# A change to a kernel

A Trainium2 kernel in raw Bass. Each change is traced through the code before it is run; then its result is given, and at the end why.

## The inputs

From the reference program:

~~~python
kernel_name = 'mk_lm_tower_d1_tok_ids256_r4_a6d926'
~~~

The reference program's inputs, by name, type and shape:

~~~text
x: int32 [8, 512]
mask_BSS_b0_1: bool [8, 512, 512]
fside_BSS_rel_dist: float32 [8, 512, 512]
L0_tok_atom_embed: float32 [100, 64]
L0_tok_neighbor_embed: float32 [100, 64]
L0_tok_w_rd: float32 [64]
L0_tok_w1: float32 [128, 64]
L0_tok_b1: float32 [64]
L0_tok_gamma: float32 [64]
L0_tok_beta: float32 [64]
L0_tok_w2: float32 [64, 64]
L0_tok_b2: float32 [64]
L0_attn_Wq_comp: float32 [64, 64]
L0_attn_Wkv_comp: float32 [64, 64]
L0_attn_Wqc: float32 [64, 48]
L0_attn_Wqr: float32 [64, 16]
L0_attn_Wkc: float32 [64, 48]
L0_attn_Wkr: float32 [64, 16]
L0_attn_Wv: float32 [64, 64]
L0_ffn_Wq_pk: float32 [64, 512]
L0_ffn_pk_keys: float32 [2, 64, 8, 32]
L0_ffn_Wq: float32 [64, 512]
L0_ffn_keys_table: float32 [32768, 64]
L0_ffn_values_table: float32 [32768, 64]
L0_ffn_Wo: float32 [512, 64]
~~~

## The kernel

This version passes the check below. Parts that the changes do not touch are left out, as marked.

~~~python
import concourse.bass as bass
from concourse import mybir
from contextlib import ExitStack
F32 = mybir.dt.float32
BF16 = mybir.dt.bfloat16
U32 = mybir.dt.uint32
U8 = mybir.dt.uint8
ALU = mybir.AluOpType
ACT = mybir.ActivationFunctionType
AX = mybir.AxisListType
P = 128
NB, T, D = 8, 512, 64
NT = T // P
H = 8
DH = 2
GH = H - DH
NK = 64
TOPK = 16
LANES = 2 * H
SLOTS = 4
EPS = 1e-5
LOW = -3.0e38
# ... lines 23 to 31 stand in the diff
        self.uses, self.at = {}, {}
        self.full_sem, self.free_sem, self.banks = full, free, banks
        for step, bank in plan:
            self.at[step] = (bank, self.uses.get(bank, 0))
            self.uses[bank] = self.uses.get(bank, 0) + 1
    def bank(self, step):
        return self.banks[self.at[step][0]]
    def full(self, step):
        return self.full_sem[self.at[step][0]]
    def free(self, step):
        return self.free_sem[self.at[step][0]]
    def wait_full(self, eng, b, step):
        bank, n = self.at[step]
        eng.wait_ge(self.full_sem[bank], b * self.uses[bank] + n + 1)
    def wait_free(self, eng, b, step):
        bank, n = self.at[step]
        eng.wait_ge(self.free_sem[bank], b * self.uses[bank] + n + 1)
    def wait_room(self, eng, b, step):
        bank, n = self.at[step]
        if n:
            eng.wait_ge(self.free_sem[bank], b * self.uses[bank] + n)
# ... lines 53 to 87 stand in the diff
def tower(nc, d, out):
    ctx = ExitStack()
    with ctx:
        def sb(name, shape, dt=F32):
            return ctx.enter_context(nc.sbuf_tensor(name, shape, dt))
        def sem(name):
            return ctx.enter_context(nc.semaphore(name))
# ... lines 95 to 102 left out
        rel = sb("rel", [P, NT, T])
        adj = sb("adj", [P, NT, T], U8)
        emb = sb("emb", [P, NT, 2 * D])
        wide = sb("wide", [P, NT, T])
# ... lines 107 to 111 left out
        hid = sb("hid", [P, NT, D])
        sq = sb("sq", [P, NT, D])
        gate = sb("gate", [P, NT, D])
        stat = sb("stat", [P, 4, NT])
        tok = sb("tok", [P, NT, D])
        lnT = sb("lnT", [D, T])
        actT = lnT[:, :]
        qT = sb("qT", [D, T])
        kT = sb("kT", [D, T])
        val = sb("val", [P, NT, D])
        sim = sb("sim", [P, NT, LANES * NK])
        prob = [sb(f"prob{i}", [P, T]) for i in range(2)]
        ropeA, ropeB = prob[0][0:D, :], prob[1][0:D, :]
# ... lines 125 to 131 stand in the diff
        cand = sb("cand", [P, H, NC])
        candi = sb("candi", [P, H, NC])
        fin = sb("fin", [P, H, TOPK])
# ... lines 135 to 137 left out
        fsum = sb("fsum", [P, 2, H])
        ident16 = sb("ident16", [P, P], BF16)
        spread = sb("spread", [P, NCHUNK, P], BF16)
# ... lines 141 to 163 stand in the diff
        names = ["T", "M", "S0", "S1", "O", "L", "D", "A"]
        banks = {n: ctx.enter_context(nc.psum_tensor(n, [P, 512], F32)) for n in names}
        front = Phase(FRONT, {n: sem("front_full_" + n) for n in names[:5]},
                      {n: sem("front_free_" + n) for n in names[:5]}, banks)
        back = Phase(BACK, {n: sem("back_full_" + n) for n in names[:5]},
# ... lines 169 to 176 stand in the diff
        blocks_in = [sem(f"blocks_in{i}") for i in range(RING)]
        block_used = sem("block_used")
        weights_in, rel_in, adj_in, ids_in = sem("weights_in"), sem("rel_in"), sem("adj_in"), sem("ids_in")
        emb_in = sem("emb_in")
# ... lines 181 to 185 left out
        qk_ready = sem("qk_ready")
        front_max, front_norm = sem("front_max"), sem("front_norm")
        back_max, back_norm = sem("back_max"), sem("back_norm")
        fin_ready, fin_exp = sem("fin_ready"), sem("fin_exp")
# ... lines 190 to 199 stand in the diff
        block = ctx.enter_context(nc.Block())
        order = ["ident", "noteye"] + [n for n in w if n not in ("ident", "noteye")]
# ... lines 202 to 208 left out
        def is_last(c):
# ... lines 210 to 226 stand in the diff
                one = bass.ds(b, 1)
                sp.dma_start(out[one, :, :].rearrange("b (t p) n -> p (b t) n", p=P), y[:, :, :]).then_inc(y_out, 16)
# ... lines 229 to 250 left out
        def _(pool):
            def gather_embeddings(b):
                pool.wait_ge(ids_in, b * 16 + 16)
                if not is_first(b):
                    front.wait_full(pool, b - 1, "nbr")
                    front.wait_full(pool, b - 1, "emb")
                hold(pool, pool_holds)
                for t in range(NT):
# ... lines 259 to 264 stand in the diff
                    pool.wait_ge(slot_free, c * TILES + g + 1)
                    hold(pool, pool_holds)
                    at = (h - DH) * TOPK
                    for s in range(TOPK):
                        pool.indirect_dma_start(rows[:, g % SLOTS, s, :], None, d["table"],
# ... lines 270 to 276 stand in the diff
        def _(pe):
            mm = nc.tensor.matmul
            def transposes(ph, b, step, parts, width):
                ph.wait_room(pe, b, step)
                if width < P:
                    hold(pe, pe_holds)
# ... lines 283 to 289 stand in the diff
                        ph.wait_free(pe, b, f"k{h}")
                    step = f"S{h},{i}"
                    ph.wait_room(pe, b, step)
# ... lines 293 to 307 left out
                for n, (h, i) in enumerate(order):
                    if i == 0 and h:
                        output(h - 1)
                    if n + 1 < len(order):
# ... lines 312 to 351 stand in the diff
                    hold(pe, pe_holds)
                    mm(front.bank(step)[0:D, :], w[lhs][lo:lo + D, :], compT[lo:lo + D, :], start=True, stop=True).then_inc(front.full(step), 1)
                front.wait_room(pe, b, "v")
                hold(pe, pe_holds)
# ... lines 356 to 375 stand in the diff
                    for s in range(2):
                        front.wait_room(pe, b, f"sim{t},{s}")
                        for g in range(2):
                            m = 2 * s + g
# ... lines 380 to 389 stand in the diff
                    back.wait_room(pe, c, f"{what}{h}")
                    if what == "q":
                        hold(pe, pe_holds)
                        mm(back.bank(f"q{h}")[0:D, :], w["wq"][:, h * D:(h + 1) * D], lnT_cur[:, :], start=True, stop=True).then_inc(back.full(f"q{h}"), 1)
                        return
                    if is_last(c) and h >= DH:
                        pe.wait_ge(slot_free, c * TILES + (h - DH + 1) * NT + SLOTS)
# ... lines 397 to 429 stand in the diff
                    v = n - 2
# ... lines 431 to 434 left out
                    if n < DH * NCHUNK:
                        dense.wait_room(pe, c, f"L{hd},{m}")
                        for i in range(3):
                            last = mm(dense.bank(f"L{hd},{m}")[:, :], spread[:, m, :], parts[i][:, hd, :], start=(i == 0), stop=(i == 2))
# ... lines 439 to 453 left out
                    if n < DH * NCHUNK:
                        dense.wait_room(pe, c, f"D{hd},{m}")
                        mm(dense.bank(f"D{hd},{m}")[:, :], spread[:, m, :], stairT[:, hd, :], start=True, stop=True).then_inc(dense.full(f"D{hd},{m}"), 1)
# ... lines 457 to 471 stand in the diff
        def _(act):
            fn = nc.scalar.activation
            def copy(ph, b, step, dst, src, scale=1.0):
                ph.wait_full(act, b, step)
                fn(dst, src, ACT.Copy, scale=scale).then_inc(ph.free(step), 1)
            def rstd(b, n):
                act.wait_ge(var_ready, b * 3 + n + 1)
# ... lines 479 to 485 stand in the diff
                    if n >= 2:
                        ph.wait_full(act, b, "P%d,%d" % order[n - 2])
                    act.wait_ge(norm_max, b * len(order) + n + 1)
                    m = (i + 1) * P
# ... lines 490 to 498 stand in the diff
                exps(0)
                yield
                for n, (h, i) in enumerate(order):
# ... lines 502 to 509 left out
                    copy(ph, b, step, probT[:, 0:i + 1, i * P:(i + 1) * P],
# ... lines 511 to 558 stand in the diff
                    v = n - 2
                    headed = v > 0 and v % NCHUNK == 0
                    done = v // NCHUNK - 1
                    if headed:
                        copy(dense, c, f"acc{done}", kvT[:, :], dense.bank(f"acc{done}")[:, :])
                    if n < DH * NCHUNK:
                        if n >= 3:
                            act.wait_ge(block_used, c * DH * NCHUNK + n - 2)
                        dense.wait_full(act, c, f"L{hd},{m}")
                        fn(dprob[n % 3][:, :], dense.bank(f"L{hd},{m}")[:, :], ACT.Exp).then_inc(dense.free(f"L{hd},{m}"), 1)
                    if headed:
                        dense.wait_full(act, c, f"kv{done}")
                        if not is_first(c):
                            act.wait_ge(kv_ready, c)
                        for t in range(NT):
                            last = fn(kv[:, t, done, :], dense.bank(f"kv{done}")[:, t * P:(t + 1) * P], ACT.Copy, scale=inv[:, t, done:done + 1])
                        last.then_inc(dense.free(f"kv{done}"), 1)
                    yield
            def keep_kv(c):
                act.wait_ge(slot_free, c * TILES + TILES + SLOTS)
                dense.wait_free(act, c, f"kv{DH - 1}")
                if not is_first(c):
                    back.wait_full(act, c - 1, "out")
# ... lines 582 to 607 stand in the diff
            V = nc.vector
            steps = [0]
            def mark(ins):
                steps[0] += 1
                ins.then_inc(vec, 1)
                return steps[0]
            def wait(n):
                dve.wait_ge(vec, n)
            def done(ins):
                wait(mark(ins))
# ... lines 618 to 628 left out
            def normalise(b, n, src, dst):
                done(V.tensor_reduce(stat[:, 0, :], src, AX.X, ALU.add))
                done(V.tensor_scalar(stat[:, 0, :], stat[:, 0, :], 1.0 / D, None, ALU.mult))
                done(V.tensor_tensor(dst, src, over(stat[:, 0, :], D), ALU.subtract))
# ... lines 633 to 638 stand in the diff
                def maxima(n):
                    h, i = order[n]
                    step = f"S{h},{i}"
                    S = ph.bank(step)
# ... lines 643 to 648 left out
                for n, (h, i) in enumerate(order):
# ... lines 650 to 653 left out
                    ph.wait_free(dve, b, f"S{h},{i}")
                    j = i % 2
# ... lines 656 to 661 stand in the diff
                for t in range(NT):
                    own = rel[:, t, t * P:(t + 1) * P]
                    n = mark(V.tensor_tensor(own, own, w["noteye"][:, :], ALU.mult))
                wait(n)
# ... lines 666 to 693 stand in the diff
                    V.tensor_tensor(ropeA[:, :], front.bank(a)[0:D, :], w[cos][:, :], ALU.mult).then_inc(front.free(a), 1)
                    front.wait_full(dve, b, s)
                    V.tensor_tensor(ropeB[:, :], front.bank(s)[0:D, :], w[sin][:, :], ALU.mult).then_inc(front.free(s), 1)
                    front.wait_free(dve, b, a)
                    front.wait_free(dve, b, s)
                    if dst is qT:
# ... lines 700 to 721 stand in the diff
                def index8(lanes, src, vals, inds, lo, m):
# ... lines 723 to 733 left out
                S, B, I = (lambda r: sim[:, t, r * NK:(r + 1) * NK]), (lambda r: best[:, r, :]), (lambda r: besti[:, r, :])
# ... lines 735 to 779 left out
                for hd in range(DH):
                    for a in range(TOPK):
                        mark(V.tensor_scalar(hots[hd][:, a, 0:NK], w["key_iota"][:, 0:NK], bestf[:, hd, a:a + 1], stair[:, hd, a:a + 1],
                                             ALU.is_equal, ALU.mult))
                        last = V.tensor_scalar(hots[hd][:, a, NK:P], w["key_iota"][:, NK:P], bestf[:, H + hd, a:a + 1], float(TOPK - a),
                                               ALU.is_equal, ALU.mult)
# ... lines 786 to 794 stand in the diff
                    done(V.tensor_tensor(lane, lane, candi[:, h:h + 2, :].unsqueeze(2).to_broadcast([P, 2, TOPK, NC]), ALU.mult))
                    done(V.tensor_reduce(bestf[:, h:h + 2, :].rearrange("p h s -> p (h s)"), hot[:, :, :], AX.X, ALU.add))
# ... lines 797 to 816 stand in the diff
                        hd, m = divmod(n - 1, NCHUNK)
                        at = dprob[(n - 1) % 3]
                        dense.wait_full(dve, c, f"D{hd},{m}")
                        dense.wait_free(dve, c, f"L{hd},{m}")
                        V.scalar_tensor_tensor(at[:, :], dense.bank(f"D{hd},{m}")[:, :], float(TOPK) + 0.5, at[:, :],
                                               ALU.is_gt, ALU.mult).then_inc(dense.free(f"D{hd},{m}"), 1)
                    yield 0
            def combine(c, g, between):
# ... lines 825 to 830 left out
                between()
# ... lines 832 to 838 stand in the diff
                else:
                    yield from attend(back, c, H, back_max, back_norm)
# ... lines 841 to 851 stand in the diff
                    if need[0] is not None and g >= need[0]:
                        need[0] = next(others, None)
                for g in range(TILES):
                    def between():
                        for _ in range(pace(g)):
                            step(g)
                    combine(c, g, between)
                while need[0] is not None:
                    step(TILES)
                section_end()
            def run(*parts):
                for part in parts:
                    yield 0
# ... lines 865 to 881 stand in the diff
            mark(V.tensor_copy(ident16[:, :], w["ident"][:, :]))
            wide_spread = spread[:, :, :].rearrange("p m (j i) -> p (m j) i", i=NK)
            mark(V.tensor_copy(wide_spread[0:NK, :, :], w["ident"][0:NK, 0:NK].unsqueeze(1).to_broadcast([NK, NK, NK])))
            mark(V.tensor_copy(wide_spread[NK:P, :, :], over(w["ident"][NK:P, NK:P], NK)))
# ... lines 886 to 911 left out
    keys = np.zeros((4, P, 4, NK), f)
# ... lines 913 to 942 left out
~~~

## The check

Each version is built for the chip and then run in the instruction-level simulator with its race detector on. The run must end, and the outputs must be finite and agree with the reference within bounds. A version can fail by a data race, a semaphore race, a deadlock, NaN or inf, wrong values, a read of memory that it has not written, or a refusal by the build. The simulator fills memory that was never written with NaN and refuses most reads of bytes that still belong to an earlier tile. The race detector takes semaphore waits and drains, with what follows from them, as order. Queue order serves between TensorE's matmuls and transposes, except in the row-tile case below; on another engine it does not order a compute instruction's write after an earlier compute instruction's read, whatever the distance. It also counts as data races, when nothing orders them, two engines on one PSUM bank and 32-partition quadrant, reads included; two matmuls from different row tiles of one tiling mode into one bank and quadrant; and two Pool instructions in which different Q7 cores both read or both write the same 16 partitions, the cores being counted from each operand's start partition. A wait on an engine's compute instruction covers its earlier compute instructions. Most reads of SBUF or PSUM bytes last written under another tensor's name are refused, padding included.

## Change 1, to the kernel above

~~~diff
--- before.py
+++ after.py
@@ -23,9 +23,14 @@
 STAIR = [(0, 1, 16), (1, 1, 8), (2, 2, 5), (4, 4, 3), (8, 8, 1)]
 NCHUNK = NK * NK // P
 GROUP = 4
-RING = 4
+RING = 2
+HOTS_AT = 5
+TOP_STEPS = HOTS_AT + DH + GH // 2 + 1
+FRONT_DENSE = (1, 2)
+BACK_TOPS = (3, 2)
 PACE_LAST = 9
-PACE = [9, 9, 9, 6]
+PACE_FIRST = 7
+PACE = [9, 9, 9, 9]
 NC = sum(na * nb for _, na, nb in STAIR)
 class Phase:
     def __init__(self, plan, full, free, banks):
@@ -53,35 +58,37 @@
     def wait_all_free(self, eng, b):
         for bank, k in self.uses.items():
             eng.wait_ge(self.free_sem[bank], b * k + k)
-def attention_plan(heads, projected):
-    plan = []
-    for h in range(heads):
-        if projected:
-            plan += [(f"q{h}", "M"), (f"k{h}", "M")]
+def attention_plan():
+    plan = [("q0", "M"), ("k0", "M")]
+    for h in range(H):
         plan += [(f"S{h},{i}", f"S{i % 2}") for i in range(NT)]
         plan += [(f"P{h},{i}", "T") for i in range(NT)]
-        plan += [(f"o{h}", "O")]
+        if h + 1 < H:
+            plan += [(f"q{h + 1}", "M"), (f"k{h + 1}", "M")]
+        plan += [(f"o{h}", "M")]
     return plan
 FRONT = ([("rel0", "T"), ("rel1", "M"), ("rel2", "S0"), ("rel3", "S1"),
-          ("nbr", "O"), ("emb", "T"), ("h", "M"), ("silu", "T"), ("tok", "O"), ("ln1", "T"),
+          ("emb", "T"), ("nbr", "O"), ("h", "M"), ("silu", "T"), ("tok", "O"), ("ln1", "T"),
           ("comp", "M"), ("qA", "S0"), ("qB", "S1"), ("kA", "O"), ("kB", "M"), ("v", "T")]
-         + attention_plan(1, False) + [("att", "M"), ("ln2", "T")]
+         + [(f"S0,{i}", f"S{i % 2}") for i in range(NT)] + [(f"P0,{i}", "T") for i in range(NT)]
+         + [("o0", "O"), ("att", "M"), ("ln2", "T")]
          + [(f"qpk{m}", bank) for m, bank in enumerate(["M", "S0", "S1", "O"])]
          + [(f"sim{t},{s}", ["T", "M", "S0", "S1", "O"][(2 * t + s) % 5]) for t in range(NT) for s in range(2)])
-BACK = attention_plan(H, True) + [("out", "M")]
+BACK = attention_plan() + [("out", "O")]
 DENSE = [use for d in range(DH) for use in
          [(f"{x}{d},{m}", x) for m in range(NCHUNK) for x in ("L", "D")] + [(f"acc{d}", "A"), (f"kv{d}", "A")]]
-RANKS = [("stair0", "T"), ("log0", "M"), ("stair1", "S0"), ("log1", "S1")]
-def merge(a, b):
+RANKS = [("stair0", "L"), ("stair1", "D")] + [(f"log{t}", "A") for t in range(NT)]
+def merge(a, b, na=1, nb=1):
     ends = object()
-    turn, other = [a, next(a)], [b, next(b)]
-    while turn is not None:
-        yield turn[1]
-        turn[1] = next(turn[0], ends)
-        if turn[1] is ends:
-            turn, other = other, None
-        elif other is not None:
-            turn, other = other, turn
+    parts = [[a, next(a), na], [b, next(b), nb]]
+    while parts:
+        for part in list(parts):
+            for _ in range(part[2]):
+                yield part[1]
+                part[1] = next(part[0], ends)
+                if part[1] is ends:
+                    parts.remove(part)
+                    break
 def drain(steps):
     for _ in steps:
         pass
@@ -125,7 +132,7 @@
         negmax = sb("negmax", [P, 2])
         psum = sb("psum", [P, 2])
         pinv = sb("pinv", [P, 2])
-        oT = sim[0:D, :, :].rearrange("p t (a n) -> p (t a) n", n=T)
+        oT = sb("oT", [D, T])
         best = sb("best", [P, LANES, TOPK])
         besti = sb("besti", [P, LANES, TOPK], U32)
         bestf = sb("bestf", [P, LANES, TOPK])
@@ -141,23 +148,22 @@
         logs = sb("logs", [P, DH, 2, NK])
         picked = sb("picked", [P, DH, NC])
         stair = sb("stair", [P, DH, TOPK])
-        hots = [wide[:, 2 * d:2 * d + 2, :].rearrange("p a n -> p (a n)").bitcast(BF16).rearrange("p (a n) -> p a n", n=P)
+        hots = [rel[:, 2 * d:2 * d + 2, :].rearrange("p a n -> p (a n)").bitcast(BF16).rearrange("p (a n) -> p a n", n=P)
                 for d in range(DH)]
         stairT = sb("stairT", [P, DH, T], BF16)
         parts = [sb(f"part{i}", [P, DH, T], BF16) for i in range(3)]
-        rest = [prob[1], prob[0]]
         dprob = [sb(f"dprob{i}", [P, T]) for i in range(3)]
+        rest = dprob[0][:, 0:DH * P].rearrange("p (h n) -> p h n", h=DH)
         kvT = sb("kvT", [P, T])
         block_rows = sb("block_rows", [P, RING, GROUP, 2 * D])
         inv = sb("inv", [P, NT, DH])
-        new_inv = sb("new_inv", [P, NT, DH])
         idx = sb("idx", [P, NT, GH * TOPK], U32)
         wgt = sb("wgt", [P, NT, GH * TOPK])
         rows = sb("rows", [P, SLOTS, TOPK, 2 * D])
         kv = sb("kv", [P, NT, H, 2 * D])
         kv_cur = sb("kv_cur", [P, NT, H, 2 * D])
-        lnT_cur = sb("lnT_cur", [D, T])
-        tok_cur = sb("tok_cur", [P, NT, D])
+        lnT_mid, lnT_cur = sb("lnT_mid", [D, T]), sb("lnT_cur", [D, T])
+        tok_mid, tok_cur = sb("tok_mid", [P, NT, D]), sb("tok_cur", [P, NT, D])
         khT = [sb(f"khT{i}", [D, T]) for i in range(2)]
         qhT = [sb(f"qhT{i}", [D, T]) for i in range(2)]
         y = sb("y", [P, NT, D])
@@ -169,8 +175,8 @@
                      {n: sem("back_free_" + n) for n in names[:5]}, banks)
         dense = Phase(DENSE, {n: sem("dense_full_" + n) for n in names[5:]},
                       {n: sem("dense_free_" + n) for n in names[5:]}, banks)
-        ranks = Phase(RANKS, {n: sem("ranks_full_" + n) for n in names[:4]},
-                      {n: sem("ranks_free_" + n) for n in names[:4]}, banks)
+        ranks = Phase(RANKS, {n: sem("ranks_full_" + n) for n in names[5:]},
+                      {n: sem("ranks_free_" + n) for n in names[5:]}, banks)
         spread_ready = sem("spread_ready")
         hot_ready, hot_used = sem("hot_ready"), sem("hot_used")
         high_done, mid_done, parts_ready = sem("high_done"), sem("mid_done"), sem("parts_ready")
@@ -190,10 +196,11 @@
         idx_ready = sem("idx_ready")
         slot_free = sem("slot_free")
         rows_in = [sem(f"rows_in{i}") for i in range(SLOTS)]
-        cur_ready = sem("cur_ready")
+        mid_ready, cur_ready = sem("mid_ready"), sem("cur_ready")
+        tok_ready = sem("tok_ready")
         kv_ready = sem("kv_ready")
         y_out = sem("y_out")
-        pe_holds, pool_holds, dve_holds = sem("pe_holds"), sem("pool_holds"), sem("dve_holds")
+        pe_holds, pool_holds, dve_holds, sp_holds = sem("pe_holds"), sem("pool_holds"), sem("dve_holds"), sem("sp_holds")
         vec = sem("vec")
         NW = 16 * len(w)
         TILES = NT * GH
@@ -210,17 +217,25 @@
             return isinstance(c, int) and c == NB - 1
         def is_first(b):
             return isinstance(b, int) and b == 0
+        def logs_of(t):
+            return ranks.bank(f"log{t}")[:, 0:DH * P].rearrange("p (h n) -> p h n", h=DH)
+        def all_tiles(steps, b):
+            for t in range(NT):
+                yield from steps(b, t)
         def hold(eng, own):
             eng.sem_inc(own, 1)
         @block.sync
         def _(sp):
             def load(b):
+                one = bass.ds(b, 1)
                 if not is_first(b):
                     front.wait_full(sp, b - 1, "rel3")
                     sp.wait_ge(emb_in, (b - 1) * 64 + 64)
-                one = bass.ds(b, 1)
                 sp.dma_start(ids[:, :], d["x"][one, :, :].rearrange("b p t -> p (b t)")).then_inc(ids_in, 16)
                 sp.dma_start(adj[:, :, :], d["adj"][one, :, :].rearrange("b (t p) j -> p (b t) j", p=P)).then_inc(adj_in, 16)
+                if not is_first(b):
+                    sp.wait_ge(hot_used, b * NT * DH)
+                    hold(sp, sp_holds)
                 sp.dma_start(rel[:, :, :], d["rel"][one, :, :].rearrange("b (t p) j -> p (b t) j", p=P)).then_inc(rel_in, 16)
             def store(b):
                 back.wait_free(sp, b, "out")
@@ -259,6 +274,8 @@
                     pool.indirect_dma_start(emb[:, t, :], None, d["embed"], bass.IndirectOffsetOnAxis(ids[:, t:t + 1], 0)).then_inc(emb_in, 16)
             def gather_rows(c):
                 for g in range(TILES):
+                    if g == 1 and not is_last(c):
+                        gather_embeddings(c + 1)
                     t, h = place(c, g)
                     if h % 2 == 0:
                         pool.wait_ge(idx_ready, (c * NT + t) * (GH // 2) + (h - DH) // 2 + 1)
@@ -270,7 +287,6 @@
                                                 bass.IndirectOffsetOnAxis(idx[:, t, at + s:at + s + 1], 0)).then_inc(rows_in[g % SLOTS], 16)
             gather_embeddings(0)
             with pool.Fori(0, NB - 1) as c:
-                gather_embeddings(c + 1)
                 gather_rows(c)
             gather_rows(NB - 1)
         @block.tensor
@@ -283,7 +299,7 @@
                 for t, a in enumerate(parts):
                     last = nc.tensor.transpose(ph.bank(step)[0:width, t * P:(t + 1) * P], a, w["ident"][:, :])
                 last.then_inc(ph.full(step), 1)
-            def attend(ph, b, heads, fetch, queries, keys, values, norm):
+            def attend(ph, b, heads, fetch, queries, keys, values, norm, project=None):
                 order = [(h, i) for h in range(heads) for i in range(NT)]
                 def scores(h, i):
                     if i == 0 and fetch is not None:
@@ -312,40 +328,53 @@
                         scores(*order[n + 1])
                     if h + 1 < heads and i in (1, 2):
                         fetch(h + 1, "qk"[i - 1])
+                    if i == 1 and h and project is not None:
+                        project(h - 1)
                     yield
                     pe.wait_ge(norm, b * len(order) + n + 1)
                     transposes(ph, b, f"P{h},{i}", [prob[i % 2][:, k * P:(k + 1) * P] for k in range(i + 1)], P)
                     yield
                 output(heads - 1)
+                yield
             def run_front(b):
+                yield
                 pe.wait_ge(rel_masked, b + 1)
                 for j in range(NT):
                     transposes(front, b, f"rel{j}", [rel[:, t, j * P:(j + 1) * P] for t in range(NT)], P)
                 pe.wait_ge(emb_in, b * 64 + 64)
                 transposes(front, b, "emb", [emb[:, t, :] for t in range(NT)], P)
+                yield
                 for j in range(NT):
                     front.wait_free(pe, b, f"rel{j}")
                 for j in range(NT):
                     last = mm(front.bank("nbr")[:, :], emb[:, j, :], relT[:, j, :], start=(j == 0), stop=(j == NT - 1))
                 last.then_inc(front.full("nbr"), 1)
+                yield
                 front.wait_free(pe, b, "emb")
                 front.wait_free(pe, b, "nbr")
                 front.wait_room(pe, b, "h")
                 for t in range(NT):
                     last = mm(front.bank("h")[:, t * D:(t + 1) * D], xT[:, t * P:(t + 1) * P], w["w1"][:, :], start=True, stop=True)
                 last.then_inc(front.full("h"), 1)
+                for _ in range(4):
+                    yield
                 pe.wait_ge(silu_ready, b + 1)
                 transposes(front, b, "silu", [hid[:, t, :] for t in range(NT)], D)
+                yield
                 front.wait_free(pe, b, "silu")
                 front.wait_room(pe, b, "tok")
                 for t in range(NT):
                     last = mm(front.bank("tok")[:, t * D:(t + 1) * D], actT[:, t * P:(t + 1) * P], w["w2"][:, :], start=True, stop=True)
                 last.then_inc(front.full("tok"), 1)
+                yield
+                yield
                 pe.wait_ge(ln_ready, b * 2 + 1)
                 transposes(front, b, "ln1", [hid[:, t, :] for t in range(NT)], D)
+                yield
                 front.wait_free(pe, b, "ln1")
                 front.wait_room(pe, b, "comp")
                 mm(front.bank("comp")[:, :], w["wcomp"][:, :], lnT[:, :], start=True, stop=True).then_inc(front.full("comp"), 1)
+                yield
                 front.wait_free(pe, b, "comp")
                 for step, lhs, lo in (("qA", "wq_a", 0), ("qB", "wq_b", 0), ("kA", "wk_a", D), ("kB", "wk_b", D)):
                     front.wait_room(pe, b, step)
@@ -356,20 +385,26 @@
                 for t in range(NT):
                     last = mm(front.bank("v")[:, t * D:(t + 1) * D], compT[D:P, t * P:(t + 1) * P], w["wv"][D:P, :], start=True, stop=True)
                 last.then_inc(front.full("v"), 1)
+                yield
+                yield
                 pe.wait_ge(qk_ready, b + 1)
                 front.wait_free(pe, b, "v")
-                drain(attend(front, b, 1, None, lambda h: qT, lambda h: kT, lambda h, k: val[:, k, :], front_norm))
+                yield from attend(front, b, 1, None, lambda h: qT, lambda h: kT, lambda h, k: val[:, k, :], front_norm)
                 front.wait_free(pe, b, "o0")
                 front.wait_room(pe, b, "att")
                 for t in range(NT):
-                    last = mm(front.bank("att")[:, t * D:(t + 1) * D], oT[:, 0, t * P:(t + 1) * P], w["ident"][0:D, 0:D], start=True, stop=True)
+                    last = mm(front.bank("att")[:, t * D:(t + 1) * D], oT[:, t * P:(t + 1) * P], w["ident"][0:D, 0:D], start=True, stop=True)
                 last.then_inc(front.full("att"), 1)
+                yield
+                yield
                 pe.wait_ge(ln_ready, b * 2 + 2)
                 transposes(front, b, "ln2", [hid[:, t, :] for t in range(NT)], D)
+                yield
                 front.wait_free(pe, b, "ln2")
                 for m in range(4):
                     front.wait_room(pe, b, f"qpk{m}")
                     mm(front.bank(f"qpk{m}")[:, :], w["wpk"][:, m * P:(m + 1) * P], lnT[:, :], start=True, stop=True).then_inc(front.full(f"qpk{m}"), 1)
+                yield
                 for m in range(4):
                     front.wait_free(pe, b, f"qpk{m}")
                 for t in range(NT):
@@ -380,10 +415,13 @@
                             last = mm(front.bank(f"sim{t},{s}")[:, g * 256:(g + 1) * 256], qpkT[:, m, t * P:(t + 1) * P],
                                       w["keys"][:, m * 256:(m + 1) * 256], start=True, stop=True)
                         last.then_inc(front.full(f"sim{t},{s}"), 1)
+                    yield
                 front.wait_all_free(pe, b)
             def run_back(c):
                 src = kv if is_last(c) else kv_cur
                 pe.wait_ge(cur_ready, c + 1)
+                pe.wait_ge(tok_ready, c + 1)
+                mm(back.bank("out")[:, 0:NT * D], w["ident"][:, :], tok_cur[:, :, :].rearrange("p t n -> p (t n)"), start=True, stop=False)
                 if not is_last(c):
                     pe.wait_ge(kv_ready, c + 1)
                 def fetch(h, what):
@@ -397,33 +435,40 @@
                     elif is_last(c):
                         dense.wait_free(pe, c, f"kv{h}")
                     transposes(back, c, f"k{h}", [src[:, t, h, :] for t in range(NT)], P)
-                yield from attend(back, c, H, fetch, lambda h: qhT[h % 2], lambda h: khT[h % 2], lambda h, k: src[:, k, h, D:2 * D], back_norm)
-                back.wait_free(pe, c, f"o{H - 1}")
-                back.wait_room(pe, c, "out")
-                for t in range(NT):
-                    for h in range(H):
-                        last = mm(back.bank("out")[:, t * D:(t + 1) * D], oT[:, h, t * P:(t + 1) * P], w["wo"][:, h * D:(h + 1) * D],
-                                  start=(h == 0), stop=(h == H - 1))
-                last.then_inc(back.full("out"), 1)
+                def project(h):
+                    back.wait_free(pe, c, f"o{h}")
+                    for t in range(NT):
+                        last = mm(back.bank("out")[:, t * D:(t + 1) * D], oT[:, t * P:(t + 1) * P], w["wo"][:, h * D:(h + 1) * D],
+                                  start=False, stop=(h == H - 1 and t == NT - 1))
+                    if h == H - 1:
+                        last.then_inc(back.full("out"), 1)
+                yield from attend(back, c, H, fetch, lambda h: qhT[h % 2], lambda h: khT[h % 2], lambda h, k: src[:, k, h, D:2 * D], back_norm, project)
+                project(H - 1)
                 back.wait_all_free(pe, c)
-            def run_ranks(b):
-                for t in range(NT):
-                    for hd in range(DH):
+            def run_ranks(b, t):
+                for k in range(TOP_STEPS):
+                    if HOTS_AT <= k - 1 < HOTS_AT + DH:
+                        hd = k - 1 - HOTS_AT
+                        if hd == 0:
+                            ranks.wait_room(pe, b, f"log{t}")
                         pe.wait_ge(hot_ready, b * NT * DH + t * DH + hd + 1)
-                        last = nc.tensor.transpose(ranks.bank(f"log{hd}")[:, t * P:(t + 1) * P],
+                        last = nc.tensor.transpose(ranks.bank(f"log{t}")[:, hd * P:(hd + 1) * P],
                                                    logs[:, hd, :, :].rearrange("p s k -> p (s k)"), w["ident"][:, :])
-                        if t == NT - 1:
-                            last.then_inc(ranks.full(f"log{hd}"), 1)
+                        if hd == DH - 1:
+                            last.then_inc(ranks.full(f"log{t}"), 1)
                         for a in range(TOPK):
                             last = mm(ranks.bank(f"stair{hd}")[:, t * P:(t + 1) * P], hots[hd][:, a, :], ident16[:, :],
                                       start=(a == 0), stop=(a == TOPK - 1))
                         last.then_inc(hot_used, 1)
-                pe.wait_ge(hot_used, b * NT * DH + NT * DH)
-                for hd in range(DH):
-                    pe.sem_inc(ranks.full(f"stair{hd}"), 1)
-                ranks.wait_all_free(pe, b)
+                    if t == NT - 1 and k == HOTS_AT + DH + 1:
+                        pe.wait_ge(hot_used, b * NT * DH + NT * DH)
+                        for hd in range(DH):
+                            pe.sem_inc(ranks.full(f"stair{hd}"), 1)
+                    if t == NT - 1 and k == TOP_STEPS - 1:
+                        ranks.wait_all_free(pe, b)
+                    yield
             def run_dense(c):
-                pe.wait_ge(parts_ready, c * DH + DH)
+                pe.wait_ge(parts_ready, c * NT + NT)
                 LOADS = NCHUNK // GROUP
                 for n in range(DH * NCHUNK + 3):
                     hd, m = divmod(n, NCHUNK)
@@ -457,15 +502,13 @@
                     yield
                 dense.wait_all_free(pe, c)
             pe.wait_ge(weights_in, NW)
-            run_front(0)
-            run_ranks(0)
-            drain(run_dense(0))
-            run_front(1)
-            run_ranks(1)
+            drain(run_front(0))
+            drain(all_tiles(run_ranks, 0))
+            drain(merge(run_front(1), run_dense(0), *FRONT_DENSE))
+            drain(all_tiles(run_ranks, 1))
             with pe.Fori(1, NB - 1) as c:
-                drain(merge(run_back(c - 1), run_dense(c)))
-                run_front(c + 1)
-                run_ranks(c + 1)
+                drain(merge(run_front(c + 1), run_dense(c), *FRONT_DENSE))
+                drain(merge(run_back(c - 1), all_tiles(run_ranks, c + 1), *BACK_TOPS))
             drain(merge(run_back(NB - 2), run_dense(NB - 1)))
             drain(run_back(NB - 1))
         @block.scalar
@@ -479,7 +522,7 @@
                 fn(stat[:, 2, :], stat[:, 1, :], ACT.Ln).then_inc(log_done, 1)
                 act.wait_ge(log_done, b * 3 + n + 1)
                 fn(stat[:, 3, :], stat[:, 2, :], ACT.Exp, scale=-0.5).then_inc(rstd_ready, 1)
-            def attend(ph, b, heads, fetch, norm_max, scored):
+            def attend(ph, b, heads, fetch, norm_max):
                 order = [(h, i) for h in range(heads) for i in range(NT)]
                 def exps(n):
                     h, i = order[n]
@@ -490,9 +533,7 @@
                     fn(prob[i % 2][:, 0:m], ph.bank(f"S{h},{i}")[:, 0:m], ACT.Exp, bias=negmax[:, i % 2:i % 2 + 1],
                        accum_out=psum[:, i % 2:i % 2 + 1]).then_inc(ph.free(f"S{h},{i}"), 1)
                 def output(h):
-                    if h == 0 and scored is not None:
-                        act.wait_ge(idx_ready, scored)
-                    copy(ph, b, f"o{h}", oT[:, h, :], ph.bank(f"o{h}")[0:D, :])
+                    copy(ph, b, f"o{h}", oT[:, :], ph.bank(f"o{h}")[0:D, :])
                 if fetch is not None:
                     fetch(0, "q")
                     fetch(0, "k")
@@ -511,48 +552,78 @@
                          ph.bank(step)[:, 0:(i + 1) * P].rearrange("p (k q) -> p k q", q=P))
                     yield
                 output(heads - 1)
+                yield
             def run_front(b):
+                yield
                 for j in range(NT):
                     copy(front, b, f"rel{j}", relT[:, j, :], front.bank(f"rel{j}")[:, :])
                 copy(front, b, "emb", xT[0:D, :], front.bank("emb")[0:D, :])
+                yield
                 copy(front, b, "nbr", xT[D:P, :], front.bank("nbr")[D:P, :], scale=w["wrd"][D:P, 0:1])
+                yield
+                yield
                 rstd(b, 0)
+                yield
                 act.wait_ge(gate_in, b + 1)
                 fn(gate[:, :, :], hid[:, :, :], ACT.Exp, scale=-1.0).then_inc(gate_exp, 1)
+                yield
+                yield
                 copy(front, b, "silu", actT[:, :], front.bank("silu")[0:D, :])
+                yield
+                yield
                 rstd(b, 1)
+                yield
                 copy(front, b, "ln1", lnT[:, :], front.bank("ln1")[0:D, :])
+                yield
                 copy(front, b, "comp", compT[:, :], front.bank("comp")[:, :])
+                yield
                 copy(front, b, "v", val[:, :, :], front.bank("v")[:, 0:NT * D].rearrange("p (t n) -> p t n", n=D))
-                drain(attend(front, b, 1, None, front_max, None if is_first(b) else b * NT * (GH // 2)))
+                yield
+                yield
+                yield from attend(front, b, 1, None, front_max)
+                yield
                 rstd(b, 2)
+                yield
                 copy(front, b, "ln2", lnT[:, :], front.bank("ln2")[0:D, :])
+                yield
                 for m in range(4):
                     copy(front, b, f"qpk{m}", qpkT[:, m, :], front.bank(f"qpk{m}")[:, :])
+                yield
                 for t in range(NT):
                     for s in range(2):
                         copy(front, b, f"sim{t},{s}", sim[:, t, s * 512:(s + 1) * 512], front.bank(f"sim{t},{s}")[:, :])
-            def fin_exps(b, t):
-                act.wait_ge(fin_ready, b * NT + t + 1)
-                fn(fin[:, :, :], fin[:, :, :], ACT.Exp).then_inc(fin_exp, 1)
+                    yield
+            def run_ranks(b, t):
+                for k in range(TOP_STEPS):
+                    if k == HOTS_AT + 1:
+                        act.wait_ge(fin_ready, b * NT + t + 1)
+                        fn(fin[:, :, :], fin[:, :, :], ACT.Exp).then_inc(fin_exp, 1)
+                    here = slice(t * P, (t + 1) * P)
+                    if k == HOTS_AT + DH + 1:
+                        ranks.wait_full(act, b, f"log{t}")
+                        fn(parts[0][:, :, here], logs_of(t), ACT.Copy).then_inc(high_done, 1)
+                    if k == HOTS_AT + DH + 2:
+                        ranks.wait_free(act, b, f"log{t}")
+                        fn(parts[1][:, :, here], rest[:, :, :], ACT.Copy).then_inc(mid_done, 1)
+                        if t == NT - 1:
+                            for hd in range(DH):
+                                copy(ranks, b, f"stair{hd}", stairT[:, hd, :], ranks.bank(f"stair{hd}")[:, :])
+                    yield
             def keep(c):
+                if not is_first(c):
+                    act.wait_ge(mid_ready, c)
+                    fn(lnT_cur[:, :], lnT_mid[:, :], ACT.Copy).then_inc(cur_ready, 1)
+                    act.wait_ge(cur_ready, c)
                 front.wait_free(act, c, "ln2")
-                fn(lnT_cur[:, :], lnT[:, :], ACT.Copy).then_inc(cur_ready, 1)
+                fn(lnT_mid[:, :], lnT[:, :], ACT.Copy).then_inc(mid_ready, 1)
+                act.wait_ge(mid_ready, c + 1)
             def run_back(c):
                 def fetch(h, what):
                     if what == "q":
                         copy(back, c, f"q{h}", qhT[h % 2][:, :], back.bank(f"q{h}")[0:D, :], scale=D ** -0.5)
                     else:
                         copy(back, c, f"k{h}", khT[h % 2][:, :], back.bank(f"k{h}")[0:D, :])
-                yield from attend(back, c, H, fetch, back_max, (c + 1) * NT * (GH // 2))
-            def run_ranks(b):
-                for hd in range(DH):
-                    copy(ranks, b, f"stair{hd}", stairT[:, hd, :], ranks.bank(f"stair{hd}")[:, :])
-                    ranks.wait_full(act, b, f"log{hd}")
-                    fn(parts[0][:, hd, :], ranks.bank(f"log{hd}")[:, :], ACT.Copy).then_inc(high_done, 1)
-                for hd in range(DH):
-                    ranks.wait_free(act, b, f"log{hd}")
-                    fn(parts[1][:, hd, :], rest[hd][:, :], ACT.Copy).then_inc(mid_done, 1)
+                yield from attend(back, c, H, fetch, back_max)
             def run_dense(c):
                 for n in range(DH * NCHUNK + 3):
                     hd, m = divmod(n, NCHUNK)
@@ -582,26 +653,21 @@
                 fn(kv_cur[:, :, :, :], kv[:, :, :, :], ACT.Copy).then_inc(kv_ready, 1)
             load_weights(act, order[1::2])
             act.wait_ge(weights_in, NW)
-            def prepare_next(c):
-                keep(c)
-                act.wait_ge(cur_ready, c + 1)
-                run_front(c + 1)
-                for t in range(NT):
-                    fin_exps(c + 1, t)
-                run_ranks(c + 1)
-            run_front(0)
-            for t in range(NT):
-                fin_exps(0, t)
-            run_ranks(0)
-            drain(run_dense(0))
-            prepare_next(0)
+            drain(run_front(0))
+            drain(all_tiles(run_ranks, 0))
+            keep(0)
+            drain(merge(run_front(1), run_dense(0), *FRONT_DENSE))
+            drain(all_tiles(run_ranks, 1))
             with act.Fori(1, NB - 1) as c:
                 keep_kv(c - 1)
-                drain(merge(run_back(c - 1), run_dense(c)))
-                prepare_next(c)
+                keep(c)
+                drain(merge(run_front(c + 1), run_dense(c), *FRONT_DENSE))
+                drain(merge(run_back(c - 1), all_tiles(run_ranks, c + 1), *BACK_TOPS))
             keep_kv(NB - 2)
+            keep(NB - 1)
             drain(merge(run_back(NB - 2), run_dense(NB - 1)))
-            keep(NB - 1)
+            act.wait_ge(mid_ready, NB)
+            fn(lnT_cur[:, :], lnT_mid[:, :], ACT.Copy).then_inc(cur_ready, 1)
             drain(run_back(NB - 1))
         @block.vector
         def _(dve):
@@ -633,6 +699,7 @@
                 done(V.tensor_tensor(sq[:, :, :], dst, dst, ALU.mult))
                 done(V.tensor_reduce(stat[:, 1, :], sq[:, :, :], AX.X, ALU.add))
                 V.tensor_scalar(stat[:, 1, :], stat[:, 1, :], 1.0 / D, EPS, ALU.mult, ALU.add).then_inc(var_ready, 1)
+                yield 0
                 dve.wait_ge(rstd_ready, b * 3 + n + 1)
             def attend(ph, b, heads, norm_max, norm, sums=lambda h: 0):
                 order = [(h, i) for h in range(heads) for i in range(NT)]
@@ -656,6 +723,7 @@
                     done(V.reciprocal(pinv[:, j:j + 1], psum[:, j:j + 1]))
                     m = (i + 1) * P
                     V.tensor_scalar(prob[j][:, 0:m], prob[j][:, 0:m], pinv[:, j:j + 1], None, ALU.mult).then_inc(norm, 1)
+                yield 0
             def run_front(b):
                 dve.wait_ge(rel_in, b * 16 + 16)
                 dve.wait_ge(adj_in, b * 16 + 16)
@@ -666,28 +734,33 @@
                 for t in range(NT):
                     last = V.tensor_tensor(rel[:, t, :], rel[:, t, :], adj[:, t, :], ALU.mult)
                 last.then_inc(rel_masked, 1)
-                yield 0
+                for _ in range(3):
+                    yield 0
                 front.wait_full(dve, b, "h")
                 if not is_first(b):
                     front.wait_full(dve, b - 1, "ln2")
                 V.tensor_tensor(gate[:, :, :], grid("h"), tiles(w["b1"][:, :]), ALU.add).then_inc(front.free("h"), 1)
                 front.wait_free(dve, b, "h")
-                normalise(b, 0, gate[:, :, :], hid[:, :, :])
+                yield from normalise(b, 0, gate[:, :, :], hid[:, :, :])
                 done(V.tensor_tensor(hid[:, :, :], hid[:, :, :], over(stat[:, 3, :], D), ALU.mult))
                 done(V.tensor_tensor(hid[:, :, :], hid[:, :, :], tiles(w["gamma"][:, :]), ALU.mult))
                 V.tensor_tensor(hid[:, :, :], hid[:, :, :], tiles(w["beta"][:, :]), ALU.add).then_inc(gate_in, 1)
+                yield 0
                 yield 0
                 dve.wait_ge(gate_exp, b + 1)
                 done(V.tensor_scalar(gate[:, :, :], gate[:, :, :], 1.0, None, ALU.add))
                 done(V.reciprocal(gate[:, :, :], gate[:, :, :]))
                 V.tensor_tensor(hid[:, :, :], hid[:, :, :], gate[:, :, :], ALU.mult).then_inc(silu_ready, 1)
                 yield 0
+                yield 0
                 front.wait_full(dve, b, "tok")
                 V.tensor_tensor(tok[:, :, :], grid("tok"), tiles(w["b2"][:, :]), ALU.add).then_inc(front.free("tok"), 1)
                 front.wait_free(dve, b, "tok")
                 front.wait_full(dve, b, "silu")
-                normalise(b, 1, tok[:, :, :], hid[:, :, :])
+                yield from normalise(b, 1, tok[:, :, :], hid[:, :, :])
                 V.tensor_tensor(hid[:, :, :], hid[:, :, :], over(stat[:, 3, :], D), ALU.mult).then_inc(ln_ready, 1)
+                yield 0
+                yield 0
                 yield 0
                 for dst, a, s, cos, sin in ((qT, "qA", "qB", "cosq", "sinq"), (kT, "kA", "kB", "cosk", "sink")):
                     front.wait_full(dve, b, a)
@@ -700,22 +773,23 @@
                         done(V.tensor_tensor(dst[:, :], ropeA[:, :], ropeB[:, :], ALU.add))
                     else:
                         V.tensor_tensor(dst[:, :], ropeA[:, :], ropeB[:, :], ALU.add).then_inc(qk_ready, 1)
+                yield 0
+                yield 0
                 yield from attend(front, b, 1, front_max, front_norm)
                 yield 0
                 front.wait_full(dve, b, "att")
                 V.tensor_tensor(tok[:, :, :], grid("att"), tok[:, :, :], ALU.add).then_inc(front.free("att"), 1)
                 front.wait_free(dve, b, "att")
                 front.wait_full(dve, b, "ln1")
-                yield 0
-                normalise(b, 2, tok[:, :, :], hid[:, :, :])
+                yield from normalise(b, 2, tok[:, :, :], hid[:, :, :])
                 V.tensor_tensor(hid[:, :, :], hid[:, :, :], over(stat[:, 3, :], D), ALU.mult).then_inc(ln_ready, 1)
-            def top(b, t):
+                for _ in range(6):
+                    yield 0
+            def top(b, t, need=0):
                 front.wait_free(dve, b, f"sim{t},0")
                 front.wait_free(dve, b, f"sim{t},1")
-                if t:
+                if t or not is_first(b):
                     dve.wait_ge(hot_used, b * NT * DH + t * DH)
-                else:
-                    front.wait_full(dve, b, f"sim{NT - 1},1")
                 done(V.tensor_copy(fsum[:, 0, :], sim[:, t, 0:H]))
                 def first8(lanes, src, vals):
                     return [mark(V.max(vals(r)[:, 0:8], src(r))) for r in lanes]
@@ -786,9 +860,12 @@
                         if a < TOPK - 1:
                             mark(last)
                     last.then_inc(hot_ready, 1)
-                    yield 0
+                    yield need if hd == DH - 1 else 0
+                here = slice(t * P, (t + 1) * P)
                 for h in range(DH, H, 2):
-                    yield 0
+                    if h == DH + 2:
+                        dve.wait_ge(high_done, b * NT + t + 1)
+                        V.tensor_tensor(rest[:, :, :], logs_of(t), parts[0][:, :, here], ALU.subtract).then_inc(ranks.free(f"log{t}"), 1)
                     lane = hot[:, :, :].rearrange("p (h s) n -> p h s n", h=2)
                     done(V.tensor_tensor(hot[:, :, :], over(finf[:, h:h + 2, :].rearrange("p h s -> p (h s)"), NC),
                                          w["iota"][:, :].unsqueeze(1).to_broadcast([P, 2 * TOPK, NC]), ALU.is_equal))
@@ -797,20 +874,16 @@
                     at = (h - DH) * TOPK
                     V.tensor_tensor(idx[:, t, at:at + 2 * TOPK], bestf[:, h:h + 2, :].rearrange("p h s -> p (h s)"),
                                     w["head_base"][:, h * TOPK:(h + 2) * TOPK], ALU.add).then_inc(idx_ready, 1)
+                    yield 0
                 dve.wait_ge(fin_exp, b * NT + t + 1)
                 done(V.tensor_reduce(fsum[:, 0, :], fin[:, :, :], AX.X, ALU.add))
                 done(V.reciprocal(fsum[:, 1, :], fsum[:, 0, :]))
-                mark(V.tensor_copy(new_inv[:, t, :], fsum[:, 1, 0:DH]))
+                mark(V.tensor_copy(inv[:, t, :], fsum[:, 1, 0:DH]))
                 done(V.tensor_tensor(wgt[:, t, :].rearrange("p (h s) -> p h s", h=GH), fin[:, DH:H, :], over(fsum[:, 1, DH:H], TOPK), ALU.mult))
-            def run_ranks(b):
-                for hd in range(DH):
-                    dve.wait_ge(high_done, b * DH + hd + 1)
-                    V.tensor_tensor(rest[hd][:, :], ranks.bank(f"log{hd}")[:, :], parts[0][:, hd, :], ALU.subtract).then_inc(ranks.free(f"log{hd}"), 1)
-                done(V.tensor_copy(inv[:, :, :], new_inv[:, :, :]))
-                for hd in range(DH):
-                    yield 0
-                    dve.wait_ge(mid_done, b * DH + hd + 1)
-                    V.tensor_tensor(parts[2][:, hd, :], rest[hd][:, :], parts[1][:, hd, :], ALU.subtract).then_inc(parts_ready, 1)
+                dve.wait_ge(mid_done, b * NT + t + 1)
+                V.tensor_tensor(parts[2][:, :, here], rest[:, :, :], parts[1][:, :, here], ALU.subtract).then_inc(parts_ready, 1)
+                dve.wait_ge(parts_ready, b * NT + t + 1)
+                yield 0
             def run_dense(c):
                 for n in range(DH * NCHUNK + 3):
                     if 1 <= n <= DH * NCHUNK:
@@ -832,7 +905,10 @@
                 wait(n)
                 V.tensor_reduce(kv[:, t, h, :], slot.rearrange("p s n -> p n s"), AX.X, ALU.add).then_inc(slot_free, 1)
             def keep(c):
-                done(V.tensor_copy(tok_cur[:, :, :], tok[:, :, :]))
+                if not is_first(c):
+                    V.tensor_copy(tok_cur[:, :, :], tok_mid[:, :, :]).then_inc(tok_ready, 1)
+                    dve.wait_ge(tok_ready, c)
+                done(V.tensor_copy(tok_mid[:, :, :], tok[:, :, :]))
             def run_back(c):
                 if is_last(c):
                     yield from attend(back, c, H, back_max, back_norm, lambda h: max(0, (h - DH + 1) * NT))
@@ -841,11 +917,7 @@
                 yield 0
                 back.wait_full(dve, c, "out")
                 dve.wait_ge(y_out, c * 16 + 16)
-                V.tensor_tensor(y[:, :, :], back.bank("out")[:, 0:NT * D].rearrange("p (t n) -> p t n", n=D), tok_cur[:, :, :], ALU.add).then_inc(back.free("out"), 1)
-                back.wait_free(dve, c, "out")
-            def prepare_next(c):
-                keep(c)
-                yield from run_front(c + 1)
+                V.tensor_copy(y[:, :, :], back.bank("out")[:, 0:NT * D].rearrange("p (t n) -> p t n", n=D)).then_inc(back.free("out"), 1)
             def weave(c, others, pace):
                 need = [next(others)]
                 def step(g):
@@ -865,17 +937,21 @@
                     yield from part
             def next_tops(c):
                 for t in range(NT):
-                    yield (t + 1) * GH
-                    yield from top(c + 1, t)
+                    yield from top(c + 1, t, (t + 1) * GH)
             def body(c):
                 if is_first(c):
-                    weave(c, run(top(0, 1), top(0, 2), top(0, 3), run_ranks(0), run_dense(0), prepare_next(c), next_tops(c), run_ranks(c + 1)), lambda g: PACE[g // GH])
+                    weave(c, run(top(0, 1), top(0, 2), top(0, 3), kept(c), merge(run_front(c + 1), run_dense(c), *FRONT_DENSE),
+                                 next_tops(c)), lambda g: PACE_FIRST)
                 elif is_last(c):
-                    weave(c, run(merge(run_back(c - 1), run_dense(c)), last_back(c)), lambda g: PACE_LAST)
+                    weave(c, run(kept(c), merge(run_back(c - 1), run_dense(c)), last_back(c)), lambda g: PACE_LAST)
                 else:
-                    weave(c, run(merge(run_back(c - 1), run_dense(c)), prepare_next(c), next_tops(c), run_ranks(c + 1)), lambda g: PACE[g // GH])
+                    weave(c, run(kept(c), merge(run_front(c + 1), run_dense(c), *FRONT_DENSE),
+                                 merge(run_back(c - 1), next_tops(c), *BACK_TOPS)), lambda g: PACE[g // GH])
+            def kept(c):
+                keep(c)
+                yield 0
             def last_back(c):
-                keep(c)
+                V.tensor_copy(tok_cur[:, :, :], tok_mid[:, :, :]).then_inc(tok_ready, 1)
                 yield from run_back(c)
             V.memset(y[:, :, :], 0.0).then_inc(slot_free, SLOTS)
             dve.wait_ge(weights_in, NW)
~~~

### Trace

1. Hunks in diff order:
 - Constants: RING 4 to 2, step counts, paces.
 - Plans: BACK puts q, k and o in M and `out` in O; RANKS moves to L, D, A; `merge` takes weights.
 - SBUF: new `oT`, `lnT_mid`, `tok_mid`; `hots` moves from wide to rel; `rest` moves to dprob[0]; `new_inv` goes.
 - Semaphores: ranks on names[5:]; new mid_ready, tok_ready, sp_holds.
 - SP: load waits on hot_used before the rel DMA. Pool: embeddings are gathered at g == 1.
 - PE: front yields; `out` is seeded from tok_cur and built per head by `project`; ranks run per tile; the loop is front with dense, then back with tops.
 - ACT: same order; the idx_ready wait before oT goes; `keep` has two stages.
 - DVE: same order; `top` includes the rank split; y becomes a copy.

2. Space. Added per partition: oT 2048, lnT_mid 2048, tok_mid 1024 = 5120 bytes. Removed: block_rows 2*4*128*4 = 4096, new_inv 32. Net +992 bytes. The total cannot be formed. Semaphores: two ranks and two blocks_in fewer, three more, so one fewer.

3. Bank M in BACK. PE issues q0, k0; in head 0 q1 (i=1), k1 (i=2); at head 1, i=0, `output(h - 1)` gives o0; then q2, k2; then o1. The plan lists q0 k0, q1 k1 o0, q2 k2 o1, ..., o7: the same order. The head of `output` is left out, as are the ACT lines that place its calls.

4. Does one oT survive eight heads? `project(h-1)` is issued at (h,1), `output(h)` at (h+1,0). ACT overwrites oT only after `wait_full` on o{h}, which covers the earlier project matmuls. RAW is held by `back.wait_free(pe, c, f"o{h}")`. Front's att precedes back's o0 on PE. Closed.

5. Accumulation in O. The seed writes 256 columns with `start=True, stop=False`; all later writes have `start=False`. The Trainium skill's PSUM page says first_mm clears the whole bank's bits on the quadrants the matmul writes, so another start in O would lose the sum there. Front also uses O, but PE drains front, ending in `front.wait_all_free`, before run_back; ranks and dense stay in L, D, A. No other start reaches O. The operands are ident [128,128] and tok_cur [128,256] in SBUF, which is legal. The K=128 seed and K=64 adds are separated by waits on later PE results. DVE reads after the one `full("out")`, with O's use count now 1.

6. tok and lnT stages. keep(1) copies tok_mid (block 0) to tok_cur, tok_ready 1, waits, then refills tok_mid; run_back(0) waits for 1. At c=7 tok_ready is 7; last_back makes it 8, which run_back(7) needs. The earlier PE seed read is covered by DVE's wait on `out`. ACT: keep(0) gives mid_ready 1; keep(c) gives cur_ready c, mid_ready c+1; the tail gives cur_ready 8. Earlier q matmuls are covered by ACT's own q copies. Values and order agree.

7. hots in rel. DVE writes them only after front's sim results, hence after PE's rel transposes. load(b) waits `hot_used` at b*8; block b-1's four tiles and two heads bring it to exactly b*8. The ids DMA stands before that wait, so Pool's gather at g == 1 can proceed while tops of block 0 still run. All writes are under the name rel.

8. sim without the idx_ready wait: can ACT overwrite block c's sim early? top(c,3) precedes run_front(c+1) on DVE; PE waits `rel_masked`, and ACT's copy waits on PE. Since a wait on an engine's compute instruction covers its earlier compute instructions, the chain holds.

9. rest and parts. ACT copies parts[0] from log{t} and raises high_done; DVE subtracts in A only after it and frees the log; ACT reads rest after that; DVE's part 2 waits mid_done. Next tile's rest write follows that wait. For dprob[0], dense(c)'s PE reads precede the log transposes that precede high_done. In the next dense, ACT's Exp waits on L, which PE issues after parts_ready c*4+4. No two engines meet in bank A.

10. inv written directly: dense(c)'s ACT reads of inv end with kv1, on ACT before run_ranks(c+1). DVE writes inv after `fin_exp`, which is later on ACT. The next dense's kv comes through parts_ready, raised after the inv write. Ordered both ways.

11. Ranks banks. log{t} is use t of A; PE waits room at b*4+t. stair0 and stair1 sit in L and D; all 16 matmuls of a tile finish before the next tile's start clears the bank's bits, so no partial sum is lost. Ranks and dense share L, D, A but PE closes each with `wait_all_free`.

12. Deadlock by step order, front: DVE s0 masks rel; PE and ACT s1 do rel and emb; s2 nbr; s3 h and the variance; ACT s4 rstd, DVE s4 gate_in; ACT s5 exp; DVE s6 silu_ready; PE s7 silu; PE s8 tok; ACT s9 rstd; PE s10 ln1; s11 comp; s12 qA to v and rope; s14 attention on all three. No step waits on a later-numbered step.

13. Tops: PE takes head 0 at k=6, head 1 at 7; ACT high at 8, mid at 9; DVE hots at 5 and 6, rest at 8, tail at 10, if the left-out part of `top` yields five times as HOTS_AT says. `next_tops` yields need (t+1)*GH before idx and wgt of that tile are rewritten; the largest is 24 = TILES, which `step(TILES)` meets.

14. Front(c+1) now precedes back(c-1). The SP lines that order load, store and block loads are left out. A store(c-1) or all blocks placed before load(c+1) would hang, but nothing printed shows that. keep_kv's `back.wait_full(act, c - 1, "out")` still names a back finished in the prior iteration.

15. Weighing. No printed line yields a race or a cycle. The riskiest new access is the long-lived sum in O, closed by `front.wait_all_free(pe, b)` before the back begins. The remaining doubt is in the unseen SP order and step counts, where the failure would be a hang. Forecast: the version passes.

Verdict before the run: it passes the check (chance of passing: 70 in 100).

### Result

The version passed the check.

## Why change 1 passed

A near version deadlocked:

~~~text
DeadlockException: Deadlock detected!
simulate(): machine quiescent with 21 timeline(s) still parked — deadlock:
  Core 0: PE waits for DVE, DVE waits for PE.
  The program has branches, so an instruction said to be still to come may never run.
  Core 0: PE is stuck at I-3317 (Matmult, kernel.py:501): dense_free_D (Sem124) is 14 and must be >= 15. DVE I-10757 (TensorScalarPtr, kernel.py:895) would add 1, but comes 9 instructions after I-10741, where DVE is stuck; 177 more instructions would add to it.
  Core 0: DVE is stuck at I-10741 (TensorTensor, 
~~~

From that version to this one:

~~~diff
--- before.py
+++ after.py
@@ -357,5 +357,5 @@
                     last = mm(front.bank("h")[:, t * D:(t + 1) * D], xT[:, t * P:(t + 1) * P], w["w1"][:, :], start=True, stop=True)
                 last.then_inc(front.full("h"), 1)
-                for _ in range(5):
+                for _ in range(4):
                     yield
                 pe.wait_ge(silu_ready, b + 1)
@@ -440,5 +440,5 @@
                     for t in range(NT):
                         last = mm(back.bank("out")[:, t * D:(t + 1) * D], oT[:, t * P:(t + 1) * P], w["wo"][:, h * D:(h + 1) * D],
-                                  start=False, stop=(h == H - 1))
+                                  start=False, stop=(h == H - 1 and t == NT - 1))
                     if h == H - 1:
                         last.then_inc(back.full("out"), 1)
@@ -567,5 +567,4 @@
                 act.wait_ge(gate_in, b + 1)
                 fn(gate[:, :, :], hid[:, :, :], ACT.Exp, scale=-1.0).then_inc(gate_exp, 1)
-                yield
                 yield
                 yield
@@ -916,4 +915,5 @@
                 else:
                     yield from attend(back, c, H, back_max, back_norm)
+                yield 0
                 back.wait_full(dve, c, "out")
                 dve.wait_ge(y_out, c * 16 + 16)
~~~

The easiest place to break is the merge of `run_front(c + 1)` with `run_dense(c)` at `FRONT_DENSE = (1, 2)`. PE, ACT and DVE each issue in program order, and dense ties them together at every chunk. A front step that waits on another engine's later step therefore stops the dense steps that engine needs first. This rule comes from the code and the message.

After priming, each round runs one front step and two dense steps. DVE reaches `front.wait_full(dve, b, "tok")` in front step 8, after dense steps 1 to 14, so it has freed D 14 times.

In this version `for _ in range(4)` puts PE's silu transposes in step 7 and the tok matmuls in step 8, ahead of PE's dense step 15. DVE is released.

In the near version five yields put tok in step 9. PE must first pass dense step 15, whose D use needs 15 frees. The message agrees: `dense_free_D` "is 14 and must be >= 15", with DVE stuck at a TensorTensor, likely the tok addition (the message is cut off). ACT's extra yield likewise moved `rstd(b, 1)` from step 9 to 10, while DVE waits for it in step 9. That shift alone was not run, but by the same count it too would likely hang.

On a chip. No chip run of this version is shown, and a pass in the simulator leaves that open.

The trace in hindsight. Step 12 decided it: its step numbers recount correctly, with silu in 7, tok in 8 and ACT's second rstd in 9. It did not name DVE's wait for tok in step 8, nor count the two dense steps per round that turn one step of slip into a hang. The final weighing instead put the bank O sum first. Step 13 rested on five yields in a left-out part of `top`. Step 14 left the SP order open, and the pass settles that no hang comes from it. The 3 to 2 merge of back with tops was never counted; the pass shows only that it runs in the simulator.

To carry over. When in-order engines each interleave two pipelines by hand-placed yields, number every cross-engine wait and its producer by step on every engine, and count the other pipeline's steps in between, since one extra yield can close a cycle.
